# Software-pipeline rebalancing: loop seam moved to two peeled steps, LayerNorm/ReLU work regrouped, and the output evacuation split over two steps

A Trainium2 kernel in raw Bass, reviewed for correctness before it was run.

## The reference

~~~python
import numpy as np
import jax
import jax.numpy as jnp
def _softmax(x, axis=-1):
    return jax.nn.softmax(x, axis=axis)
def _gelu(x):
    return jax.nn.gelu(x, approximate=True)
def _silu(x):
    return jax.nn.silu(x)
def _sigmoid(x):
    return jax.nn.sigmoid(x)
def _layernorm(x, axis=-1, eps=1e-05):
    m = jnp.mean(x, axis=axis, keepdims=True)
    v = jnp.var(x, axis=axis, keepdims=True)
    return (x - m) / jnp.sqrt(v + eps)
def _scatter_add(tgt, idx, src, axis=0):
    return tgt.at[idx].add(src)
def _segment_sum(src, seg, n):
    return jax.ops.segment_sum(src, seg, n)
kernel_name = 'mk_adj_preln_d2_adj_r2_410171'
def setup_inputs(seed: int=0):
    np.random.seed(seed)
    _w = jnp.asarray
    def _rec_inputs():
        import jax
        import jax.numpy as jnp
        _gk = jax.random.key(seed)
        x = -0.0003929 + 0.9999 * jax.random.normal(jax.random.fold_in(_gk, 1), (8, 1024, 256), jnp.float32)
        _a = jax.random.bernoulli(jax.random.fold_in(_gk, 2), 0.00195312, (8, 1024, 1024))
        _a = jnp.logical_or(_a, jnp.swapaxes(_a, -1, -2))
        _a = jnp.logical_or(_a, jnp.eye(1024, dtype=bool))
        _af = _a.astype(jnp.float32)
        _af = _af * jax.random.uniform(jax.random.fold_in(_gk, 3), (8, 1024, 1024), jnp.float32, 0.05, 1)
        adj = _af
        return (x, adj)
    x, adj = _rec_inputs()
    def _L0_gnn_setup():
        import jax, jax.numpy as jnp
        import numpy as np
        B, N, C_IN, C_OUT = (8, 2048, 256, 256)
        key = jax.random.key(seed)
        k1, k2, k3, k4 = jax.random.split(key, 4)
        node_features = jax.random.normal(k1, (B, N, C_IN), dtype=jnp.float32)
        adj_matrix = jax.random.uniform(k2, (B, N, N), dtype=jnp.float32)
        W = jax.random.normal(k3, (C_IN, C_OUT), dtype=jnp.float32) / np.sqrt(C_IN)
        b = jax.random.normal(k4, (C_OUT,), dtype=jnp.float32) * 0.01
        return {'node_features': node_features, 'adj_matrix': adj_matrix, 'W': W, 'b': b}
    _L0_gnn_all = _L0_gnn_setup()
    _L0_gnn_in = {k: v for k, v in _L0_gnn_all.items() if k in ('W', 'b')}
    del _L0_gnn_all
    def _L1_gnn_setup():
        import jax, jax.numpy as jnp
        import numpy as np
        B, N, D = (8, 1024, 256)
        key = jax.random.key(seed)
        ks = jax.random.split(key, 8)
        scale = 0.5 / np.sqrt(D)
        x = jax.random.normal(ks[0], (B, N, D), dtype=jnp.float32)
        adj = jax.random.uniform(ks[1], (B, N, N), dtype=jnp.float32)
        Wq_w = jax.random.normal(ks[2], (D, D), dtype=jnp.float32) * scale
        Wk_w = jax.random.normal(ks[3], (D, D), dtype=jnp.float32) * scale
        Wv_w = jax.random.normal(ks[4], (D, D), dtype=jnp.float32) * scale
        Wq_b = jnp.zeros((D,), dtype=jnp.float32)
        Wk_b = jnp.zeros((D,), dtype=jnp.float32)
        Wv_b = jnp.zeros((D,), dtype=jnp.float32)
        return {'x': x, 'adj': adj, 'Wq_w': Wq_w, 'Wq_b': Wq_b, 'Wk_w': Wk_w, 'Wk_b': Wk_b, 'Wv_w': Wv_w, 'Wv_b': Wv_b}
    _L1_gnn_all = _L1_gnn_setup()
    _L1_gnn_in = {k: v for k, v in _L1_gnn_all.items() if k in ('Wq_w', 'Wq_b', 'Wk_w', 'Wk_b', 'Wv_w', 'Wv_b')}
    del _L1_gnn_all
    return {'x': x, 'adj': adj, 'L0_gnn_W': _L0_gnn_in['W'], 'L0_gnn_b': _L0_gnn_in['b'], 'L1_gnn_Wq_w': _L1_gnn_in['Wq_w'], 'L1_gnn_Wq_b': _L1_gnn_in['Wq_b'], 'L1_gnn_Wk_w': _L1_gnn_in['Wk_w'], 'L1_gnn_Wk_b': _L1_gnn_in['Wk_b'], 'L1_gnn_Wv_w': _L1_gnn_in['Wv_w'], 'L1_gnn_Wv_b': _L1_gnn_in['Wv_b']}
def reference(x, adj, L0_gnn_W, L0_gnn_b, L1_gnn_Wq_w, L1_gnn_Wq_b, L1_gnn_Wk_w, L1_gnn_Wk_b, L1_gnn_Wv_w, L1_gnn_Wv_b):
    import jax
    import jax.numpy as jnp
    def _L0_gnn_ref(node_features, adj_matrix, W, b):
        import jax, jax.numpy as jnp
        import numpy as np
        B, N, C_IN, C_OUT = (8, 2048, 256, 256)
        num_neighbours = adj_matrix.sum(axis=-1, keepdims=True)
        h = jnp.einsum('bni,io->bno', node_features, W) + b
        h = jnp.einsum('bnm,bmo->bno', adj_matrix, h)
        return h / num_neighbours
    def _L1_gnn_ref(x, adj, Wq_w, Wq_b, Wk_w, Wk_b, Wv_w, Wv_b):
        import jax, jax.numpy as jnp
        import numpy as np
        B, N, D = (8, 1024, 256)
        query = jnp.einsum('bnd,od->bno', x, Wq_w) + Wq_b
        keyt = jnp.einsum('bnd,od->bno', x, Wk_w) + Wk_b
        value = jnp.einsum('bnd,od->bno', x, Wv_w) + Wv_b
        weight = jnp.einsum('bqd,bkd->bqk', query, keyt)
        weight = adj * jnp.exp(weight)
        weight = weight / jnp.sum(weight, axis=2, keepdims=True)
        return jnp.einsum('bqk,bkd->bqd', weight, value)
    h = jnp.maximum(_layernorm(x, axis=-1), 0.0)
    x = x + _L0_gnn_ref(h, adj, L0_gnn_W, L0_gnn_b)
    h = jnp.maximum(_layernorm(x, axis=-1), 0.0)
    x = x + _L1_gnn_ref(h, adj, L1_gnn_Wq_w, L1_gnn_Wq_b, L1_gnn_Wk_w, L1_gnn_Wk_b, L1_gnn_Wv_w, L1_gnn_Wv_b)
    return x
_drawn_inputs = setup_inputs
def setup_inputs(seed=0):
    import zlib
    import numpy as np
    out = dict(_drawn_inputs(seed))
    spreads = {'L1_gnn_Wq_b': (0.0, 0.1), 'L1_gnn_Wk_b': (0.0, 0.8), 'L1_gnn_Wv_b': (0.0, 0.1)}
    factors = {'L0_gnn_b': 6.888}
    for name, (base, spread) in spreads.items():
        noise = np.random.default_rng([zlib.crc32(name.encode()), seed]).standard_normal(out[name].shape)
        drawn = base * np.exp(spread * noise) if base else spread * noise
        out[name] = jnp.asarray(drawn.astype(out[name].dtype))
    for name, factor in factors.items():
        out[name] = (out[name] * factor).astype(out[name].dtype)
    return out
~~~

## The kernel before

This version passed the check below.

~~~python
import concourse.bass as bass
from concourse import mybir
from contextlib import ExitStack
F32 = mybir.dt.float32
F32R = mybir.dt.float32r
ALU = mybir.AluOpType
ACT = mybir.ActivationFunctionType
AX = mybir.AxisListType
P = 128
EPS = 1e-5
def build(nc, x, adj, w0, b0, wq, bq, wk, bk, wv, bv, out):
    B, N, C = x.shape
    CH = C // P
    Q = 512
    NC = N // Q
    KT = N // P
    QT = Q // P
    TILES = NC * KT
    MH = N // Q
    VW = C + 2
    assert (CH, NC, KT, QT, TILES, MH) == (2, 2, 8, 4, 16, 2)
    LOOPS = B - 2
    adj_v = adj.rearrange("b (c r p) (h m) -> b c h p r m", c=NC, p=P, h=MH)
    x_v = x.rearrange("b (r p) d -> b p r d", p=P)
    out_v = out.rearrange("b (c r p) d -> b c p r d", c=NC, p=P)
    with ExitStack() as ctx:
        def sb(name, shape, dt=F32):
            return ctx.enter_context(nc.sbuf_tensor(name, shape, dt))
        def ps(name, shape):
            return ctx.enter_context(nc.psum_tensor(name, shape, F32))
        def sem(name):
            return ctx.enter_context(nc.semaphore(name))
        rows = sb("rows", [P, MH, QT, Q])
        a_t = sb("a_t", [P, NC, KT, Q])
        a_hi = sb("a_hi", [P, 2, Q], F32R)
        a_lo = sb("a_lo", [P, 2, Q], F32R)
        x_in = sb("x_in", [P, KT, C])
        xb = sb("xb", [P, KT, C])
        hf = sb("hf", [P, 2, C])
        h0_hi = sb("h0_hi", [P, KT, C], F32R)
        h0_lo = sb("h0_lo", [P, KT, C], F32R)
        g_hi = sb("g_hi", [P, CH, Q], F32R)
        g_lo = sb("g_lo", [P, CH, Q], F32R)
        scrap = sb("scrap", [P, Q])
        rsum = sb("rsum", [P, NC, MH, QT])
        rsum2 = sb("rsum2", [P, QT])
        rinv0 = sb("rinv0", [P, QT])
        x1 = sb("x1", [P, KT, C])
        h1 = sb("h1", [P, QT, C])
        ht_hi = sb("ht_hi", [P, CH, N], F32R)
        ht_lo = sb("ht_lo", [P, CH, N], F32R)
        z_hi = sb("z_hi", [P, CH, N], F32R)
        z_lo = sb("z_lo", [P, CH, N], F32R)
        v_hi = sb("v_hi", [P, KT, VW], F32R)
        v_lo = sb("v_lo", [P, KT, C], F32R)
        gk = sb("gk", [P, KT])
        pf = sb("pf", [P, Q])
        p_hi = sb("p_hi", [P, 2, Q], F32R)
        p_lo = sb("p_lo", [P, 2, Q], F32R)
        rinv1 = sb("rinv1", [P, QT])
        o_sb = sb("o_sb", [P, QT, C])
        st0 = sb("st0", [P, QT, 6])
        mv0 = sb("mv0", [P, NC, QT, 2])
        ve0 = sb("ve0", [P, NC, QT])
        nm0 = sb("nm0", [P, NC, QT])
        rstd0 = sb("rstd0", [P, NC, QT])
        nmr0 = sb("nmr0", [P, NC, QT])
        st1 = sb("st1", [P, 2, 6])
        mv1 = sb("mv1", [P, 2, 2, 2])
        ve1 = sb("ve1", [P, 2, 2])
        nm1 = sb("nm1", [P, 2, 2])
        rstd1 = sb("rstd1", [P, 2, 2])
        nmr1 = sb("nmr1", [P, 2, 2])
        ident = sb("ident", [P, P])
        ones = sb("ones", [P, P])
        mhalf = sb("mhalf", [P, QT])
        w_hi = sb("w_hi", [P, CH, C], F32R)
        w_lo = sb("w_lo", [P, CH, C], F32R)
        m_hi = sb("m_hi", [P, CH, C], F32R)
        m_lo = sb("m_lo", [P, CH, C], F32R)
        wv_hi = sb("wv_hi", [P, CH, VW], F32R)
        wv_lo = sb("wv_lo", [P, CH, VW], F32R)
        b0_all = sb("b0_all", [P, C])
        bv_all = sb("bv_all", [P, C])
        bqk = sb("bqk", [P, 2, CH])
        bprod = sb("bprod", [P, CH])
        bz = sb("bz", [P, CH])
        s0 = sb("s0", [P, 1])
        w_f = x1[:, 0:CH, :]
        wq_f = x1[:, CH:2 * CH, :]
        wk_f = x1[:, 2 * CH:3 * CH, :]
        wv_f = x1[:, 3 * CH:4 * CH, :]
        bank_t = ps("bank_t", [P, Q])
        bank_s = ps("bank_s", [P, Q])
        agg = ps("agg", [P, CH, Q])
        att = ps("att", [P, QT, Q])
        rows_in = [sem(f"rows_in{h}") for h in range(MH)]
        x_got = sem("x_got")
        weights_in = sem("weights_in")
        biases_in = sem("biases_in")
        stored = sem("stored")
        ident_zero = sem("ident_zero")
        ident_ready = sem("ident_ready")
        bprod_ready = sem("bprod_ready")
        setup_pe = sem("setup_pe")
        setup_dve = sem("setup_dve")
        weights_ready = sem("weights_ready")
        tr_done = sem("tr_done")
        ah_done = sem("ah_done")
        y_done = sem("y_done")
        ht_done = sem("ht_done")
        z_done = sem("z_done")
        v_done = sem("v_done")
        s_done = sem("s_done")
        pv_done = sem("pv_done")
        a_hi_ready = sem("a_hi_ready")
        a_t_ready = sem("a_t_ready")
        rsum_ready = sem("rsum_ready")
        exp_ready = sem("exp_ready")
        g_hi_ready = sem("g_hi_ready")
        ht_hi_ready = sem("ht_hi_ready")
        z_hi_ready = sem("z_hi_ready")
        v_hi_ready = sem("v_hi_ready")
        hf_ready = sem("hf_ready")
        h1_ready = sem("h1_ready")
        a_lo_ready = sem("a_lo_ready")
        p_ready = sem("p_ready")
        p_hi_ready = sem("p_hi_ready")
        p_lo_ready = sem("p_lo_ready")
        g_lo_ready = sem("g_lo_ready")
        rsum2_ready = sem("rsum2_ready")
        rinv0_ready = sem("rinv0_ready")
        ht_lo_ready = sem("ht_lo_ready")
        z_lo_ready = sem("z_lo_ready")
        v_lo_ready = sem("v_lo_ready")
        gk_ready = sem("gk_ready")
        h0_hi_ready = sem("h0_hi_ready")
        h0_ready = sem("h0_ready")
        x1_ready = sem("x1_ready")
        x1_tile = sem("x1_tile")
        bn0 = sem("bn0")
        mv0_ready = sem("mv0_ready")
        st0_ready = sem("st0_ready")
        bn1 = sem("bn1")
        mv1_ready = sem("mv1_ready")
        st1_ready = sem("st1_ready")
        rinv1_ready = sem("rinv1_ready")
        out_ready = sem("out_ready")
        pow0 = sem("pow0")
        ln0_ready = sem("ln0_ready")
        pow1 = sem("pow1")
        ln1_ready = sem("ln1_ready")
        xb_ready = sem("xb_ready")
        x1b_ready = sem("x1b_ready")
        def nth(per, batch, n, by=1):
            value = (batch * per + (n + 1)) * by
            return max(value, 0) if isinstance(value, int) else value
        def turns(eng, step, setup):
            setup()
            for s in range(TILES):
                step(-1, s, False, True, True, False)
            step(0, 0, True, True, True, False)
            with eng.Fori(0, LOOPS) as i:
                for s in range(1, TILES):
                    step(i, s, True, True, True, True)
                step(i + 1, 0, True, True, True, True)
            for s in range(1, TILES):
                step(B - 2, s, True, True, False, True)
            step(B - 1, 0, True, False, False, True)
            for s in range(1, TILES):
                step(B - 1, s, True, False, False, True)
            step(B, 0, False, False, False, True)
        def norm_steps(i, s, layer1, layer0):
            if s in (1, 2) and layer1:
                return i, 1, s - 1
            if s in (9, 10) and layer0:
                return i + 1, 0, s - 9
            return None
        def relu_steps(i, s, layer1, layer0):
            return norm_steps(i, s - 1, layer1, layer0)
        def prep_steps(i, s, layer1, layer0):
            if s == 4 and layer1:
                return i, 1
            if s == 12 and layer0:
                return i + 1, 0
            return None
        def h0_steps(i, s, layer0, after):
            if 10 <= s and after:
                return i + 2, s - 10
            if s < 2 and layer0:
                return i + 1, 6 + s
            return None
        block = ctx.enter_context(nc.Block())
        @block.sync
        def _(sp):
            def load_rows(a, c, h):
                sp.dma_start(rows[:, h], adj_v[a, c, h]).then_inc(rows_in[h], 16)
            def load_x(a):
                sp.dma_start(x_in[:, :, :], x_v[a]).then_inc(x_got, 16)
            def setup():
                load_x(0)
                load_rows(0, 0, 0)
                load_rows(0, 0, 1)
            def step(i, s, layer1, layer0, after, before):
                b, a = i, i + 1
                c, t = s // KT, s % KT
                if s == 4 and after:
                    sp.wait_ge(xb_ready, nth(NC, a, 1))
                    sp.wait_ge(hf_ready, nth(KT, a, KT - 1))
                    load_x(a + 1)
                if t in (3, 7) and (layer0 if c == 0 else after):
                    sp.wait_ge(tr_done, nth(TILES, a, s))
                    sp.wait_ge(rsum_ready, nth(TILES, a, s))
                    load_rows(a + c, 1 - c, t // QT)
                if t == 0 and (before if c == 0 else layer1):
                    ob = b - 1 if c == 0 else b
                    sp.wait_ge(out_ready, nth(NC, ob, 1 - c))
                    sp.dma_start(out_v[ob, 1 - c], o_sb[:, :, :]).then_inc(stored, 16)
            turns(sp, step, setup)
            sp.wait_ge(stored, nth(NC, B - 1, NC - 1, 16))
        @block.gpsimd
        def _(pool):
            def add_b0(a, c):
                pool.wait_ge(x_got, nth(1, a, 0, 16))
                pool.wait_ge(x1_ready, nth(4, a - 1, 2 * c + 1))
                pool.tensor_tensor(xb[:, QT * c:QT * c + QT], x_in[:, QT * c:QT * c + QT],
                                   b0_all[:, None, :].to_broadcast([P, QT, C]),
                                   ALU.add).then_inc(xb_ready, 1)
            def rstd_x(a, c):
                pool.wait_ge(st0_ready, nth(NC, a, c))
                pool.wait_ge(hf_ready, nth(KT, a - 1, QT * c + QT - 1))
                pool.tensor_tensor(rstd0[:, c], ve0[:, c], mhalf[:, 0:QT], ALU.pow).then_inc(pow0, 1)
                pool.wait_ge(pow0, nth(NC, a, c))
                pool.tensor_tensor(nmr0[:, c], nm0[:, c], rstd0[:, c], ALU.mult).then_inc(ln0_ready, 1)
            def setup():
                pool.memset(ident[:, :], 0.0).then_inc(ident_zero, 1)
                pool.memset(mhalf[:, :], -0.5)
                pool.wait_ge(ident_zero, 1)
                pool.affine_select(out=ident[:, :], in_=ident[:, :], compare_op=ALU.not_equal,
                                   fill=1.0, base=0, pattern=[[-1, P]],
                                   channel_multiplier=1).then_inc(ident_ready, 1)
                pool.wait_ge(ident_ready, 1)
                rstd_x(0, 0)
                rstd_x(0, 1)
                pool.wait_ge(biases_in, 4 * 16)
                add_b0(0, 0)
            def step(i, s, layer1, layer0, after, before):
                a = i + 1
                ready = relu_steps(i, s - 1, layer1, layer0)
                if ready:
                    n, c, pair = ready
                    r = QT * c + 2 * pair
                    pool.wait_ge(h1_ready, nth(KT, n, r + 1))
                    pool.tensor_tensor(x1[:, r:r + 2], x1[:, r:r + 2],
                                       bv_all[:, None, :].to_broadcast([P, 2, C]),
                                       ALU.add).then_inc(x1b_ready, 1)
                if s == 3 and layer0:
                    add_b0(a, 1)
                if s == 11 and after:
                    add_b0(a + 1, 0)
                if s == 6 and after:
                    rstd_x(a + 1, 0)
                if s == 13 and after:
                    rstd_x(a + 1, 1)
                norm = norm_steps(i, s, layer1, layer0)
                if norm:
                    n, c, pair = norm
                    pool.wait_ge(st1_ready, nth(4, n, 2 * c + pair))
                    pool.tensor_tensor(rstd1[:, pair], ve1[:, pair], mhalf[:, 0:2],
                                       ALU.pow).then_inc(pow1, 1)
                    pool.wait_ge(pow1, nth(4, n, 2 * c + pair))
                    pool.tensor_tensor(nmr1[:, pair], nm1[:, pair], rstd1[:, pair],
                                       ALU.mult).then_inc(ln1_ready, 1)
            turns(pool, step, setup)
        @block.scalar
        def _(act):
            def h0_relu(a, r):
                act.wait_ge(ln0_ready, nth(NC, a, r // QT))
                act.wait_ge(h0_ready, nth(KT, a, r - 2))
                act.activation(hf[:, r % 2], x_in[:, r], ACT.Relu,
                               bias=nmr0[:, r // QT, r % QT:r % QT + 1],
                               scale=rstd0[:, r // QT, r % QT:r % QT + 1]).then_inc(hf_ready, 1)
            def h1_relu(n, cc, pair):
                act.wait_ge(ln1_ready, nth(4, n, 2 * cc + pair))
                if pair == 0:
                    act.wait_ge(ht_done, nth(4, n, 2 * cc - 1))
                for k in range(2):
                    r = 2 * pair + k
                    act.activation(h1[:, r], x1[:, QT * cc + r], ACT.Relu,
                                   bias=nmr1[:, pair, k:k + 1],
                                   scale=rstd1[:, pair, k:k + 1]).then_inc(h1_ready, 1)
            def setup():
                for dst, src in ((w_f, w0), (wq_f, wq), (wk_f, wk), (wv_f, wv)):
                    act.dma_start(dst, src.rearrange("(t p) d -> p t d", p=P)).then_inc(weights_in, 16)
                act.dma_start(b0_all[:, :], b0.rearrange("(a d) -> a d", a=1)
                              .to_broadcast([P, C])).then_inc(biases_in, 16)
                act.dma_start(bv_all[:, :], bv.rearrange("(a d) -> a d", a=1)
                              .to_broadcast([P, C])).then_inc(biases_in, 16)
                with nc.allow_non_contiguous_dma(reason="two vectors of 256 down the partitions"):
                    act.dma_start(bqk[:, 0], bq.rearrange("(t p) -> p t", p=P)).then_inc(biases_in, 16)
                    act.dma_start(bqk[:, 1], bk.rearrange("(t p) -> p t", p=P)).then_inc(biases_in, 16)
                for r in range(6):
                    h0_relu(0, r)
            def step(i, s, layer1, layer0, after, before):
                b, a = i, i + 1
                c, t = s // KT, s % KT
                prep = prep_steps(i, s, layer1, layer0)
                if prep:
                    n, half = prep
                    cols = slice(Q * half, Q * half + Q)
                    for k, bank in enumerate((bank_t, bank_s)):
                        act.wait_ge(ht_done, nth(4, n, 2 * half + k))
                        act.activation(ht_hi[:, k, cols], bank[:, :], ACT.Copy).then_inc(ht_hi_ready, 1)
                    for k, bank in enumerate((bank_s, bank_t)):
                        act.wait_ge(z_done, nth(4, n, 2 * half + k))
                        act.activation(z_hi[:, k, cols], bank[:, :], ACT.Identity,
                                       bias=bz[:, k:k + 1]).then_inc(z_hi_ready, 1)
                    for k, bank in enumerate((bank_s, bank_t) * 2):
                        act.wait_ge(v_done, nth(KT, n, QT * half + k))
                        act.activation(v_hi[:, QT * half + k, 0:C], bank[:, 0:C],
                                       ACT.Copy).then_inc(v_hi_ready, 1)
                if layer1:
                    act.wait_ge(s_done, nth(TILES, b, s))
                    if t in (0, 4) and c == 0:
                        act.wait_ge(gk_ready, nth(KT, b, t + QT - 1))
                    act.activation(bank_s[:, :], bank_s[:, :], ACT.Exp,
                                   bias=gk[:, t:t + 1]).then_inc(exp_ready, 1)
                relu = relu_steps(i, s, layer1, layer0)
                if relu and relu[2]:
                    h1_relu(*relu)
                if t == 0 and (layer0 if c else layer1):
                    n = a if c else b
                    for k in range(CH):
                        if k == 0:
                            act.wait_ge(ah_done, nth(TILES, n, (s - 1) % TILES))
                        act.activation(g_hi[:, k], agg[:, k], ACT.Copy).then_inc(g_hi_ready, 1)
                if layer0:
                    act.wait_ge(p_ready, nth(TILES, a - 1, s))
                    act.wait_ge(tr_done, nth(TILES, a, s))
                    act.activation(a_t[:, c, t], bank_t[:, :], ACT.Copy).then_inc(a_t_ready, 1)
                    act.wait_ge(a_t_ready, nth(TILES, a, s))
                    act.activation(a_hi[:, s % 2], a_t[:, c, t], ACT.Copy).then_inc(a_hi_ready, 1)
                    if t % QT == 0:
                        act.wait_ge(rows_in[t // QT], nth(NC, a, c, 16))
                    if t == 0:
                        act.wait_ge(rsum2_ready, nth(NC, a - 1, c))
                    act.activation(scrap[:, :], rows[:, t // QT, t % QT], ACT.Copy,
                                   accum_out=rsum[:, c, t // QT, t % QT:t % QT + 1]).then_inc(rsum_ready, 1)
                if relu and not relu[2]:
                    h1_relu(*relu)
                h0 = h0_steps(i, s, layer0, after)
                if h0:
                    h0_relu(*h0)
            turns(act, step, setup)
        @block.vector
        def _(dve):
            def h0_split(a, r):
                dve.wait_ge(hf_ready, nth(KT, a, r))
                dve.wait_ge(ah_done, nth(TILES, a - 1, KT + r))
                dve.tensor_copy(h0_hi[:, r], hf[:, r % 2]).then_inc(h0_hi_ready, 1)
                dve.wait_ge(h0_hi_ready, nth(KT, a, r))
                dve.tensor_tensor(h0_lo[:, r], hf[:, r % 2], h0_hi[:, r],
                                  ALU.subtract).then_inc(h0_ready, 1)
            def stats_x(a, c):
                dve.wait_ge(x_got, nth(1, a, 0, 16))
                for r in range(QT):
                    dve.bn_stats(st0[:, r], x_in[:, QT * c + r]).then_inc(bn0, 1)
                dve.wait_ge(bn0, nth(KT, a, QT * c + QT - 1))
            def moments_x(a, c):
                for r in range(QT):
                    dve.bn_aggr(mv0[:, c, r], st0[:, r]).then_inc(mv0_ready, 1)
                dve.wait_ge(ln0_ready, nth(NC, a - 1, c))
                dve.wait_ge(mv0_ready, nth(KT, a, QT * c + QT - 1))
                dve.tensor_scalar(ve0[:, c], mv0[:, c, :, 1], EPS, None, ALU.add)
                dve.tensor_scalar(nm0[:, c], mv0[:, c, :, 0], -1.0, None, ALU.mult).then_inc(st0_ready, 1)
            links = [0]
            def link(ins):
                links[0] += 1
                ins.then_inc(setup_dve, 1)
                dve.wait_ge(setup_dve, links[0])
            def setup():
                for c in range(NC):
                    stats_x(0, c)
                    moments_x(0, c)
                for r in range(6):
                    h0_split(0, r)
                dve.memset(ones[:, :], 1.0)
                dve.memset(v_hi[:, :, C:VW].bitcast(F32), 1.0)
                dve.memset(wv_hi[:, :, C + 1:VW].bitcast(F32), 0.0)
                dve.memset(wv_lo[:, :, C + 1:VW].bitcast(F32), 0.0)
                dve.wait_ge(biases_in, 4 * 16)
                dve.wait_ge(weights_in, 4 * 16)
                dve.tensor_tensor(bprod[:, :], bqk[:, 0], bqk[:, 1], ALU.mult).then_inc(bprod_ready, 1)
                link(dve.tensor_copy(w_hi[:, :, :], w_f))
                dve.tensor_tensor(w_lo[:, :, :], w_f, w_hi[:, :, :], ALU.subtract)
                dve.wait_ge(setup_pe, 1)
                for k in range(CH):
                    link(dve.tensor_copy(m_hi[:, k], att[:, k, 0:C]))
                    dve.tensor_tensor(m_lo[:, k], att[:, k, 0:C], m_hi[:, k], ALU.subtract)
                    link(dve.tensor_copy(wv_hi[:, k, 0:C + 1], att[:, CH + k, 0:C + 1]))
                    dve.tensor_tensor(wv_lo[:, k, 0:C + 1], att[:, CH + k, 0:C + 1],
                                      wv_hi[:, k, 0:C + 1], ALU.subtract)
                link(dve.tensor_copy(bz[:, :], att[:, 0, C:C + CH]))
                dve.tensor_copy(s0[:, :], att[:, 0, C + CH:C + CH + 1]).then_inc(weights_ready, 1)
                dve.wait_ge(weights_ready, 1)
            def step(i, s, layer1, layer0, after, before):
                b, a = i, i + 1
                c, t = s // KT, s % KT
                prep = prep_steps(i, s, layer1, layer0)
                if prep:
                    n, half = prep
                    cols = slice(Q * half, Q * half + Q)
                    for k, bank in enumerate((bank_t, bank_s)):
                        dve.wait_ge(ht_hi_ready, nth(4, n, 2 * half + k))
                        dve.tensor_tensor(ht_lo[:, k, cols], bank[:, :], ht_hi[:, k, cols],
                                          ALU.subtract).then_inc(ht_lo_ready, 1)
                    for k, bank in enumerate((bank_s, bank_t)):
                        dve.wait_ge(z_hi_ready, nth(4, n, 2 * half + k))
                        dve.scalar_tensor_tensor(z_lo[:, k, cols], bank[:, :], bz[:, k:k + 1],
                                                 z_hi[:, k, cols], ALU.add,
                                                 ALU.subtract).then_inc(z_lo_ready, 1)
                    for k, bank in enumerate((bank_s, bank_t) * 2):
                        kt = QT * half + k
                        dve.wait_ge(v_hi_ready, nth(KT, n, kt))
                        dve.tensor_tensor(v_lo[:, kt], bank[:, 0:C], v_hi[:, kt, 0:C],
                                          ALU.subtract).then_inc(v_lo_ready, 1)
                        dve.tensor_scalar(gk[:, kt:kt + 1], bank[:, C:C + 1], s0[:, 0:1], None,
                                          ALU.add).then_inc(gk_ready, 1)
                if layer1:
                    dve.wait_ge(exp_ready, nth(TILES, b, s))
                    dve.wait_ge(a_t_ready, nth(TILES, b, s))
                    dve.wait_ge(p_lo_ready, nth(TILES, b, s - 1))
                    dve.tensor_tensor(pf[:, :], bank_s[:, :], a_t[:, c, t], ALU.mult).then_inc(p_ready, 1)
                norm = norm_steps(i, s, layer1, layer0)
                if norm:
                    n, cc, pair = norm
                    dve.wait_ge(y_done, nth(4, n, 2 * cc + pair))
                    dve.wait_ge(rinv0_ready, nth(NC, n, cc))
                    dve.wait_ge(xb_ready, nth(NC, n, cc))
                    for k in range(2):
                        r = 2 * pair + k
                        ins = dve.scalar_tensor_tensor(x1[:, QT * cc + r], bank_t[:, C * k:C * k + C],
                                                       rinv0[:, r:r + 1], xb[:, QT * cc + r],
                                                       ALU.mult, ALU.add)
                    ins.then_inc(x1_ready, 1)
                if layer1:
                    dve.wait_ge(p_ready, nth(TILES, b, s))
                    dve.tensor_copy(p_hi[:, s % 2], pf[:, :]).then_inc(p_hi_ready, 1)
                if norm:
                    dve.wait_ge(x1_ready, nth(4, n, 2 * cc + pair))
                    for k in range(2):
                        dve.bn_stats(st1[:, k], x1[:, QT * cc + 2 * pair + k]).then_inc(bn1, 1)
                    dve.wait_ge(bn1, nth(KT, n, QT * cc + 2 * pair + 1))
                if s in (6, 13) and after:
                    stats_x(a + 1, s // KT)
                if layer1:
                    dve.wait_ge(p_hi_ready, nth(TILES, b, s))
                    dve.tensor_tensor(p_lo[:, s % 2], pf[:, :], p_hi[:, s % 2],
                                      ALU.subtract).then_inc(p_lo_ready, 1)
                if t == 0 and (layer0 if c else layer1):
                    n = a if c else b
                    for k in range(CH):
                        dve.wait_ge(g_hi_ready, nth(4, n, 2 * (1 - c) + k))
                        dve.tensor_tensor(g_lo[:, k], agg[:, k], g_hi[:, k],
                                          ALU.subtract).then_inc(g_lo_ready, 1)
                if layer0:
                    dve.wait_ge(a_hi_ready, nth(TILES, a, s))
                    dve.tensor_tensor(a_lo[:, s % 2], a_t[:, c, t], a_hi[:, s % 2],
                                      ALU.subtract).then_inc(a_lo_ready, 1)
                if norm:
                    n, cc, pair = norm
                    for k in range(2):
                        dve.bn_aggr(mv1[:, pair, k], st1[:, k]).then_inc(mv1_ready, 1)
                    dve.wait_ge(mv1_ready, nth(KT, n, QT * cc + 2 * pair + 1))
                    dve.tensor_scalar(ve1[:, pair], mv1[:, pair, :, 1], EPS, None, ALU.add)
                    dve.tensor_scalar(nm1[:, pair], mv1[:, pair, :, 0], -1.0, None,
                                      ALU.mult).then_inc(st1_ready, 1)
                if s in (6, 13) and after:
                    moments_x(a + 1, s // KT)
                h0 = h0_steps(i, s, layer0, after)
                if h0:
                    h0_split(*h0)
                if t == 0 and (before if c == 0 else layer1):
                    ob = b - 1 if c == 0 else b
                    oc = 1 - c
                    dve.wait_ge(pv_done, nth(TILES, ob, (s - 1) % TILES))
                    dve.reciprocal(rinv1[:, :], att[:, :, C]).then_inc(rinv1_ready, 1)
                    dve.wait_ge(rinv1_ready, nth(NC, ob, oc))
                    dve.wait_ge(x1b_ready, nth(4, ob, 2 * oc + 1))
                    dve.wait_ge(stored, nth(NC, ob, oc - 1, 16))
                    for r in range(QT):
                        ins = dve.scalar_tensor_tensor(o_sb[:, r], att[:, r, 0:C], rinv1[:, r:r + 1],
                                                       x1[:, QT * oc + r], ALU.mult, ALU.add)
                    ins.then_inc(out_ready, 1)
                if t == 0 and (layer0 if c else layer1):
                    n = a if c else b
                    dve.wait_ge(rsum_ready, nth(TILES, n, (s - 1) % TILES))
                    dve.tensor_tensor(rsum2[:, :], rsum[:, 1 - c, 0], rsum[:, 1 - c, 1], ALU.add).then_inc(rsum2_ready, 1)
                    dve.wait_ge(rsum2_ready, nth(NC, n, 1 - c))
                    dve.reciprocal(rinv0[:, :], rsum2[:, :]).then_inc(rinv0_ready, 1)
            turns(dve, step, setup)
        @block.tensor
        def _(pe):
            def three(dst, l_hi, l_lo, r_hi, r_lo, start, stop):
                n = r_lo.shape[-1]
                pe.matmul(dst, l_hi, r_hi, start=start, stop=False)
                pe.matmul(dst[:, 0:n], l_hi, r_lo, start=False, stop=False)
                return pe.matmul(dst, l_lo, r_hi, start=False, stop=stop)
            def setup():
                pe.wait_ge(ident_ready, 1)
                pe.wait_ge(bprod_ready, 1)
                pe.wait_ge(biases_in, 4 * 16)
                pe.wait_ge(weights_in, 4 * 16)
                for k in range(CH):
                    ch = slice(P * k, P * k + P)
                    for o in range(CH):
                        pe.matmul(att[:, k, 0:C], wk_f[:, o, ch], wq_f[:, o, :],
                                  start=(o == 0), stop=(o == CH - 1))
                    for o in range(CH):
                        pe.transpose(att[:, CH + k, P * o:P * o + P], wv_f[:, o, ch], ident[:, :])
                    for o in range(CH):
                        pe.matmul(att[:, CH + k, C:C + 1], wk_f[:, o, ch], bqk[:, 0, o:o + 1],
                                  start=(o == 0), stop=(o == CH - 1))
                for k in range(CH):
                    for o in range(CH):
                        pe.matmul(att[:, 0, C + k:C + k + 1], wq_f[:, o, P * k:P * k + P],
                                  bqk[:, 1, o:o + 1], start=(o == 0), stop=(o == CH - 1))
                for o in range(CH):
                    mm = pe.matmul(att[:, 0, C + CH:C + CH + 1], ones[:, :], bprod[:, o:o + 1],
                                   start=(o == 0), stop=(o == CH - 1))
                mm.then_inc(setup_pe, 1)
                pe.wait_ge(weights_ready, 1)
            def step(i, s, layer1, layer0, after, before):
                b, a = i, i + 1
                c, t = s // KT, s % KT
                def free_t_of_transposes(n, tile):
                    pe.wait_ge(a_t_ready, nth(TILES, n, tile))
                def scores():
                    if prep:
                        pe.wait_ge(gk_ready, nth(KT, prep[0], QT * prep[1] + 2))
                    elif s == 0:
                        pe.wait_ge(p_ready, nth(TILES, b - 1, TILES - 1))
                    else:
                        pe.wait_ge(p_ready, nth(TILES, b, s - 1))
                    for k in range(CH):
                        mm = three(bank_s[:, :], z_hi[:, k, P * t:P * t + P], z_lo[:, k, P * t:P * t + P],
                                   ht_hi[:, k, Q * c:Q * c + Q], ht_lo[:, k, Q * c:Q * c + Q],
                                   k == 0, k == CH - 1)
                    mm.then_inc(s_done, 1)
                def aggregate(n, tile):
                    m = tile % KT
                    if m == 0:
                        pe.wait_ge(g_lo_ready, nth(4, n, 4 * (tile // KT) // 2 - 1))
                    if tile < KT:
                        pe.wait_ge(h0_ready, nth(KT, n, m))
                    pe.wait_ge(a_lo_ready, nth(TILES, n, tile))
                    for k in range(CH):
                        ch = slice(P * k, P * k + P)
                        mm = three(agg[:, k], h0_hi[:, m, ch], h0_lo[:, m, ch],
                                   a_hi[:, tile % 2], a_lo[:, tile % 2], m == 0, m == KT - 1)
                    mm.then_inc(ah_done, 1)
                def transposes():
                    if t % QT == 0:
                        pe.wait_ge(rows_in[t // QT], nth(NC, a, c, 16))
                    if norm:
                        pe.wait_ge(x1_ready, nth(4, norm[0], 2 * norm[1] + norm[2]))
                    elif prep:
                        pe.wait_ge(gk_ready, nth(KT, prep[0], QT * prep[1] + 3))
                    else:
                        free_t_of_transposes(a, s - 1)
                    h, m = t // QT, t % QT
                    for r in range(QT):
                        mm = pe.transpose(bank_t[:, P * r:P * r + P], rows[:, h, r, P * m:P * m + P],
                                          ident[:, :])
                    mm.then_inc(tr_done, 1)
                def values(n, tile):
                    kt = tile % KT
                    if kt == 0:
                        pe.wait_ge(out_ready, nth(NC, n, tile // KT - 1))
                    pe.wait_ge(p_lo_ready, nth(TILES, n, tile))
                    for r in range(QT):
                        q = slice(P * r, P * r + P)
                        mm = three(att[:, r, 0:VW], p_hi[:, tile % 2, q], p_lo[:, tile % 2, q],
                                   v_hi[:, kt], v_lo[:, kt], kt == 0, kt == KT - 1)
                    mm.then_inc(pv_done, 1)
                def y_pair(n, cc, pair):
                    pe.wait_ge(g_lo_ready, nth(4, n, 2 * cc + 1))
                    if layer0:
                        free_t_of_transposes(a, s - 1)
                    elif pair:
                        pe.wait_ge(x1_ready, nth(4, n, 2 * cc))
                    else:
                        free_t_of_transposes(n, TILES - 1)
                    for r in range(2):
                        q = slice(P * (2 * pair + r), P * (2 * pair + r) + P)
                        for k in range(CH):
                            mm = three(bank_t[:, C * r:C * r + C], g_hi[:, k, q], g_lo[:, k, q],
                                       w_hi[:, k], w_lo[:, k], k == 0, k == CH - 1)
                    mm.then_inc(y_done, 1)
                def prep_transposes(n, half):
                    pe.wait_ge(h1_ready, nth(KT, n, QT * half + QT - 1))
                    if layer0:
                        free_t_of_transposes(a, s - 1)
                    for k, bank in enumerate((bank_t, bank_s)):
                        if k and layer1:
                            pe.wait_ge(p_ready, nth(TILES, b, s - 1))
                        for r in range(QT):
                            mm = pe.transpose(bank[:, P * r:P * r + P], h1[:, r, P * k:P * k + P],
                                              ident[:, :])
                        mm.then_inc(ht_done, 1)
                def prep_z_and_v(n, half):
                    cols = slice(Q * half, Q * half + Q)
                    pe.wait_ge(ht_lo_ready, nth(4, n, 2 * half + 1))
                    for d, bank in enumerate((bank_s, bank_t)):
                        for k in range(CH):
                            dd = slice(P * d, P * d + P)
                            mm = three(bank[:, :], m_hi[:, k, dd], m_lo[:, k, dd],
                                       ht_hi[:, k, cols], ht_lo[:, k, cols], k == 0, k == CH - 1)
                        mm.then_inc(z_done, 1)
                    for r, bank in enumerate((bank_s, bank_t) * 2):
                        if r < 2:
                            pe.wait_ge(z_lo_ready, nth(4, n, 2 * half + r))
                        else:
                            pe.wait_ge(gk_ready, nth(KT, n, QT * half + r - 2))
                        kt = QT * half + r
                        for k in range(CH):
                            mm = three(bank[:, 0:VW], ht_hi[:, k, P * kt:P * kt + P],
                                       ht_lo[:, k, P * kt:P * kt + P], wv_hi[:, k], wv_lo[:, k],
                                       k == 0, k == CH - 1)
                        mm.then_inc(v_done, 1)
                norm = norm_steps(i, s, layer1, layer0)
                prep = prep_steps(i, s, layer1, layer0)
                late = (b - 1, TILES - 1) if s == 0 else (b, s - 1)
                has_late = before if s == 0 else layer1
                agg_of = (b, TILES - 1) if s == 0 else (a, s - 1)
                has_agg = layer1 if s == 0 else layer0
                if prep:
                    prep_transposes(*prep)
                    if has_late:
                        values(*late)
                    prep_z_and_v(*prep)
                if layer1:
                    scores()
                if norm:
                    y_pair(*norm)
                if has_agg:
                    aggregate(*agg_of)
                if layer0:
                    transposes()
                if has_late and not prep:
                    values(*late)
            turns(pe, step, setup)
_INS = ["x", "adj", "L0_gnn_W", "L0_gnn_b", "L1_gnn_Wq_w", "L1_gnn_Wq_b", "L1_gnn_Wk_w",
        "L1_gnn_Wk_b", "L1_gnn_Wv_w", "L1_gnn_Wv_b"]
def kernel(**inputs):
    import numpy as _np
    import concourse.bacc as _bacc
    from concourse.bass_utils import run_bass_kernel_spmd as _run
    nc = _bacc.Bacc("TRN2", target_bir_lowering=False, num_devices=1)
    arrays, args = {}, []
    for name in _INS:
        a = _np.ascontiguousarray(inputs[name])
        arrays[f"in_{name}_dram"] = a
        args.append(nc.dram_tensor(f"in_{name}_dram", a.shape, mybir.dt.from_np(a.dtype),
                                   kind="ExternalInput").ap())
    out = nc.dram_tensor("out_dram", inputs["x"].shape, F32, kind="ExternalOutput").ap()
    build(nc, *args, out)
    r = _run(nc, [arrays], core_ids=[0])
    return r.results[0]["out_dram"]
~~~

## The change

The change evens out the work per pipeline step. Result rows 0-1 are produced at `t == 0` and rows 2-3 at `t == 1`, so the store moves to `t == 1` and the loop is peeled by two steps instead of one. The h0 ReLU/split pairs move to steps 13-15 and 5, and the x statistics and rstd work to steps 7 and 11. The row-sum reciprocal and the pair-0 h1 ReLU are issued earlier in their step, so that consumers wait less.

~~~diff
--- before.py
+++ after.py
@@ -158,19 +158,23 @@
         def turns(eng, step, setup):
             setup()
             for s in range(TILES):
                 step(-1, s, False, True, True, False)
-            step(0, 0, True, True, True, False)
+            for s in range(2):
+                step(0, s, True, True, True, False)
             with eng.Fori(0, LOOPS) as i:
-                for s in range(1, TILES):
+                for s in range(2, TILES):
                     step(i, s, True, True, True, True)
-                step(i + 1, 0, True, True, True, True)
-            for s in range(1, TILES):
+                for s in range(2):
+                    step(i + 1, s, True, True, True, True)
+            for s in range(2, TILES):
                 step(B - 2, s, True, True, False, True)
-            step(B - 1, 0, True, False, False, True)
-            for s in range(1, TILES):
+            for s in range(2):
                 step(B - 1, s, True, False, False, True)
-            step(B, 0, False, False, False, True)
+            for s in range(2, TILES):
+                step(B - 1, s, True, False, False, True)
+            for s in range(2):
+                step(B, s, False, False, False, True)
         def norm_steps(i, s, layer1, layer0):
             if s in (1, 2) and layer1:
                 return i, 1, s - 1
             if s in (9, 10) and layer0:
@@ -184,13 +188,13 @@
             if s == 12 and layer0:
                 return i + 1, 0
             return None
         def h0_steps(i, s, layer0, after):
-            if 10 <= s and after:
-                return i + 2, s - 10
-            if s < 2 and layer0:
-                return i + 1, 6 + s
-            return None
+            if s >= 13 and after:
+                return [(i + 2, 2 * (s - 13) + k) for k in range(2)]
+            if s == 5 and layer0:
+                return [(i + 1, 6 + k) for k in range(2)]
+            return []
         block = ctx.enter_context(nc.Block())
         @block.sync
         def _(sp):
             def load_rows(a, c, h):
@@ -203,17 +207,17 @@
                 load_rows(0, 0, 1)
             def step(i, s, layer1, layer0, after, before):
                 b, a = i, i + 1
                 c, t = s // KT, s % KT
-                if s == 4 and after:
+                if s == 5 and after:
                     sp.wait_ge(xb_ready, nth(NC, a, 1))
                     sp.wait_ge(hf_ready, nth(KT, a, KT - 1))
                     load_x(a + 1)
                 if t in (3, 7) and (layer0 if c == 0 else after):
                     sp.wait_ge(tr_done, nth(TILES, a, s))
                     sp.wait_ge(rsum_ready, nth(TILES, a, s))
                     load_rows(a + c, 1 - c, t // QT)
-                if t == 0 and (before if c == 0 else layer1):
+                if t == 1 and (before if c == 0 else layer1):
                     ob = b - 1 if c == 0 else b
                     sp.wait_ge(out_ready, nth(NC, ob, 1 - c))
                     sp.dma_start(out_v[ob, 1 - c], o_sb[:, :, :]).then_inc(stored, 16)
             turns(sp, step, setup)
@@ -245,8 +249,12 @@
                 pool.wait_ge(biases_in, 4 * 16)
                 add_b0(0, 0)
             def step(i, s, layer1, layer0, after, before):
                 a = i + 1
+                if s == 7 and after:
+                    rstd_x(a + 1, 0)
+                if s == 11 and after:
+                    rstd_x(a + 1, 1)
                 ready = relu_steps(i, s - 1, layer1, layer0)
                 if ready:
                     n, c, pair = ready
                     r = QT * c + 2 * pair
@@ -257,12 +265,8 @@
                 if s == 3 and layer0:
                     add_b0(a, 1)
                 if s == 11 and after:
                     add_b0(a + 1, 0)
-                if s == 6 and after:
-                    rstd_x(a + 1, 0)
-                if s == 13 and after:
-                    rstd_x(a + 1, 1)
                 norm = norm_steps(i, s, layer1, layer0)
                 if norm:
                     n, c, pair = norm
                     pool.wait_ge(st1_ready, nth(4, n, 2 * c + pair))
@@ -325,10 +329,12 @@
                         act.wait_ge(gk_ready, nth(KT, b, t + QT - 1))
                     act.activation(bank_s[:, :], bank_s[:, :], ACT.Exp,
                                    bias=gk[:, t:t + 1]).then_inc(exp_ready, 1)
                 relu = relu_steps(i, s, layer1, layer0)
-                if relu and relu[2]:
+                if relu:
                     h1_relu(*relu)
+                for h0 in h0_steps(i, s, layer0, after):
+                    h0_relu(*h0)
                 if t == 0 and (layer0 if c else layer1):
                     n = a if c else b
                     for k in range(CH):
                         if k == 0:
@@ -345,13 +351,8 @@
                     if t == 0:
                         act.wait_ge(rsum2_ready, nth(NC, a - 1, c))
                     act.activation(scrap[:, :], rows[:, t // QT, t % QT], ACT.Copy,
                                    accum_out=rsum[:, c, t // QT, t % QT:t % QT + 1]).then_inc(rsum_ready, 1)
-                if relu and not relu[2]:
-                    h1_relu(*relu)
-                h0 = h0_steps(i, s, layer0, after)
-                if h0:
-                    h0_relu(*h0)
             turns(act, step, setup)
         @block.vector
         def _(dve):
             def h0_split(a, r):
@@ -372,8 +373,13 @@
                 dve.wait_ge(ln0_ready, nth(NC, a - 1, c))
                 dve.wait_ge(mv0_ready, nth(KT, a, QT * c + QT - 1))
                 dve.tensor_scalar(ve0[:, c], mv0[:, c, :, 1], EPS, None, ALU.add)
                 dve.tensor_scalar(nm0[:, c], mv0[:, c, :, 0], -1.0, None, ALU.mult).then_inc(st0_ready, 1)
+            def result_rows(oc, r0):
+                for r in (r0, r0 + 1):
+                    ins = dve.scalar_tensor_tensor(o_sb[:, r], att[:, r, 0:C], rinv1[:, r:r + 1],
+                                                   x1[:, QT * oc + r], ALU.mult, ALU.add)
+                return ins
             links = [0]
             def link(ins):
                 links[0] += 1
                 ins.then_inc(setup_dve, 1)
@@ -425,8 +431,14 @@
                         dve.tensor_tensor(v_lo[:, kt], bank[:, 0:C], v_hi[:, kt, 0:C],
                                           ALU.subtract).then_inc(v_lo_ready, 1)
                         dve.tensor_scalar(gk[:, kt:kt + 1], bank[:, C:C + 1], s0[:, 0:1], None,
                                           ALU.add).then_inc(gk_ready, 1)
+                if t == 0 and (layer0 if c else layer1):
+                    n = a if c else b
+                    dve.wait_ge(rsum_ready, nth(TILES, n, (s - 1) % TILES))
+                    dve.tensor_tensor(rsum2[:, :], rsum[:, 1 - c, 0], rsum[:, 1 - c, 1], ALU.add).then_inc(rsum2_ready, 1)
+                    dve.wait_ge(rsum2_ready, nth(NC, n, 1 - c))
+                    dve.reciprocal(rinv0[:, :], rsum2[:, :]).then_inc(rinv0_ready, 1)
                 if layer1:
                     dve.wait_ge(exp_ready, nth(TILES, b, s))
                     dve.wait_ge(a_t_ready, nth(TILES, b, s))
                     dve.wait_ge(p_lo_ready, nth(TILES, b, s - 1))
@@ -442,17 +454,19 @@
                         ins = dve.scalar_tensor_tensor(x1[:, QT * cc + r], bank_t[:, C * k:C * k + C],
                                                        rinv0[:, r:r + 1], xb[:, QT * cc + r],
                                                        ALU.mult, ALU.add)
                     ins.then_inc(x1_ready, 1)
+                if t == 1 and (before if c == 0 else layer1):
+                    result_rows(0 if c else 1, 2).then_inc(out_ready, 1)
                 if layer1:
                     dve.wait_ge(p_ready, nth(TILES, b, s))
                     dve.tensor_copy(p_hi[:, s % 2], pf[:, :]).then_inc(p_hi_ready, 1)
                 if norm:
                     dve.wait_ge(x1_ready, nth(4, n, 2 * cc + pair))
                     for k in range(2):
                         dve.bn_stats(st1[:, k], x1[:, QT * cc + 2 * pair + k]).then_inc(bn1, 1)
                     dve.wait_ge(bn1, nth(KT, n, QT * cc + 2 * pair + 1))
-                if s in (6, 13) and after:
+                if s in (7, 11) and after:
                     stats_x(a + 1, s // KT)
                 if layer1:
                     dve.wait_ge(p_hi_ready, nth(TILES, b, s))
                     dve.tensor_tensor(p_lo[:, s % 2], pf[:, :], p_hi[:, s % 2],
@@ -474,31 +488,20 @@
                     dve.wait_ge(mv1_ready, nth(KT, n, QT * cc + 2 * pair + 1))
                     dve.tensor_scalar(ve1[:, pair], mv1[:, pair, :, 1], EPS, None, ALU.add)
                     dve.tensor_scalar(nm1[:, pair], mv1[:, pair, :, 0], -1.0, None,
                                       ALU.mult).then_inc(st1_ready, 1)
-                if s in (6, 13) and after:
+                if s in (7, 11) and after:
                     moments_x(a + 1, s // KT)
-                h0 = h0_steps(i, s, layer0, after)
-                if h0:
+                for h0 in h0_steps(i, s, layer0, after):
                     h0_split(*h0)
                 if t == 0 and (before if c == 0 else layer1):
-                    ob = b - 1 if c == 0 else b
-                    oc = 1 - c
+                    ob, oc = (b, 0) if c else (b - 1, 1)
                     dve.wait_ge(pv_done, nth(TILES, ob, (s - 1) % TILES))
                     dve.reciprocal(rinv1[:, :], att[:, :, C]).then_inc(rinv1_ready, 1)
                     dve.wait_ge(rinv1_ready, nth(NC, ob, oc))
                     dve.wait_ge(x1b_ready, nth(4, ob, 2 * oc + 1))
-                    dve.wait_ge(stored, nth(NC, ob, oc - 1, 16))
-                    for r in range(QT):
-                        ins = dve.scalar_tensor_tensor(o_sb[:, r], att[:, r, 0:C], rinv1[:, r:r + 1],
-                                                       x1[:, QT * oc + r], ALU.mult, ALU.add)
-                    ins.then_inc(out_ready, 1)
-                if t == 0 and (layer0 if c else layer1):
-                    n = a if c else b
-                    dve.wait_ge(rsum_ready, nth(TILES, n, (s - 1) % TILES))
-                    dve.tensor_tensor(rsum2[:, :], rsum[:, 1 - c, 0], rsum[:, 1 - c, 1], ALU.add).then_inc(rsum2_ready, 1)
-                    dve.wait_ge(rsum2_ready, nth(NC, n, 1 - c))
-                    dve.reciprocal(rinv0[:, :], rsum2[:, :]).then_inc(rinv0_ready, 1)
+                    dve.wait_ge(stored, nth(NC, ob, oc, 16))
+                    result_rows(oc, 0)
             turns(dve, step, setup)
         @block.tensor
         def _(pe):
             def three(dst, l_hi, l_lo, r_hi, r_lo, start, stop):
~~~

## The check

The check is the build for the chip, then a run in the instruction-level simulator with its race detector on. The run must end, and the outputs must be finite and agree with the reference within bounds. The ways it can end:

A. it passes
B. a data race: two accesses to the same memory (SBUF, PSUM or DRAM) that nothing orders, a PSUM bank conflict among them
C. a semaphore race: a wait that different increments can meet, or an increment or clear that is not ordered with a wait and can change what the wait sees
D. deadlock or hang: instructions wait on each other for ever, whether the build finds the cycle, the simulator stops, or the run times out
E. NaN or inf turns up in an output or on the way
F. wrong values: finite, but they differ from the reference by more than the check allows
G. a read of memory that was never written or still holds another tile's data, or an access out of bounds
H. the build refuses the kernel: no space, an operand or instruction that the hardware rules do not allow, or a check of the builder such as low-precision accumulation
I. the chip stops the program with an error

## The review, before the run

Least trusted place: the handshake on `o_sb` between DVE and SP, because both its split and its wait value changed.

**o_sb / stored / out_ready.** DVE writes `o_sb` and SP stores it. SP waits `out_ready` before the DMA, and DVE waits `stored` before overwriting.
- `nth(per, batch, n, by)` is `(batch*per + n + 1)*by`. The old wait `nth(NC, ob, oc - 1, 16)` equals `(2*ob + oc)*16`, meaning every store before this one. For the first result that is 0.
- The new wait is `dve.wait_ge(stored, nth(NC, ob, oc, 16))`, which equals `(2*ob + oc + 1)*16`. That count includes the store of the result about to be written.

First trip through it:
- At step(0, 0), `t == 0` and `c == 0`, but `before` is False, so the block is skipped.
- At step(0, 8), the loop's first trip, `c == 1` and `layer1` is True, so `ob, oc = (0, 0)`. DVE waits `stored >= 16`.
- `stored` is incremented only by `sp.dma_start(out_v[ob, 1 - c], ...)`. Its first issue is SP step(0, 9), after `sp.wait_ge(out_ready, nth(NC, 0, 0))`, that is `out_ready >= 1`.
- `out_ready` is incremented only by `result_rows(0 if c else 1, 2).then_inc(out_ready, 1)`, which DVE reaches at step(0, 9), behind the blocked wait.

DVE waits for SP and SP waits for DVE, with `stored` = 0 and `out_ready` = 0. No other increment of either semaphore exists. The remaining engines then drain: ACT lacks `p_ready` for tile 9, PE lacks `a_lo_ready`, and nothing finishes. The right bound here is still `oc - 1`.

**Anything failing before step(0, 8)?**
- `hf` (2 slots): `h0_relu` waits `h0_ready` for row r-2. Pairs at 13, 14, 15 and 5 give rows 0-7 in order, matching the DVE order. Safe.
- `h0_hi`/`h0_lo`: `h0_split` waits `ah_done` of tile `KT + r`. Rows 4-5 at s=15 need tiles 12-13, aggregated at steps 13-14. Rows 6-7 at s=5 are ready before tile 6 is aggregated at step 7. Safe.
- `x_in`: the load at s=5 waits `xb_ready` for half 1 (pool, s=3) and all eight `hf_ready`. Stats at s=7 wait `x_got`. Safe.
- `st0`/`ve0`/`rstd0`: stats at s=7 and s=11 use `s // KT` = 0 and 1. Pool waits `st0_ready` and the old `hf_ready`. `h0_relu` rows 4-5 at s=15 find `ln0_ready` set by s=11. Safe.
- Pool at s=11 runs `rstd_x` before the x1 bias add. It needs DVE step 11 and the old `hf_ready`, and neither waits on that add. No cycle.
- `h1`: pair 0 at s=2/10 waits `ln1_ready` from the previous step's pool work and the earlier `ht_done`. Safe.
- `rsum2`/`rinv0` earlier in DVE: needs `rsum_ready` of tile s-1, which ACT finished without needing this step. `rinv0` readers are at s=1,2,9,10 on the same engine, behind its wait for `rinv0_ready`, and its wait for `x1_ready` follows them before the next reciprocal. Safe for `rsum2` and `rinv0` themselves.
- `x1` against delayed rows 2-3: at s=9 the norm writes `x1[:, 0:2]` and the result reads `x1[:, 2:4]`. At s=1 it is 4:6 against 6:8. Disjoint.
- `att`: `values` for a new group waits `out_ready`, now incremented after rows 2-3, so PE cannot overwrite them early. No new PSUM bank sharing appears.
- Seam: steps 0-1 peeled and 2-15 in the loop cover every (batch, step) once on each engine, so the totals agree.

Shapes, dtypes and SBUF allocation are unchanged, so the build has nothing new to refuse. The arithmetic is unchanged, so there is no numeric route to failure.

The skill page "Debugging Trainium Hangs" names an unsatisfiable set of semaphore waits as a usual cause of a kernel-level hang, and this is one.

A 1%, B 1.5%, C 1%, D 95%, E 0.3%, F 0.5%, G 0.3%, H 0.3%, I 0.1%.

Forecast: D

## The result

The version deadlocked.

~~~text
DeadlockException: Deadlock detected!
simulate(): machine quiescent with 17 timeline(s) still parked — deadlock:
  core 0 I-1670: parked on SemWait { wait: SyncWait { sync_type: semaphore, id: 105, ant_name: Some("stored"), wait_mode: sem_ge_reg, wait_value: None, wait_reg: Some("DVE_tmp_1667") }, receive_overhead_ns: 7 }
  core 0 I-1671: parked on DeviceAcquire { device: Engine { engine: DVE, component: WAIT_STAGE }, role: OTHER, parts: DeviceParts { mask: 65535, mode: 0 } }
  core 0 I-1673: parked on DeviceAcquire { device: Engine { engine: DVE, component: WAIT_STAGE }, role: OTHER, parts: DeviceParts { mask: 65535, mode: 0 } }
  core 0 I-274: parked on SemWait { wait: SyncWait { sync_type: semaphore, id: 150, ant_name: Some("st1_ready"), wait_mode: sem_ge_reg, wait_value: None, wait_reg: Some("Pool_tmp_271") }, receive_overhead_ns: 35 }
  core 0 I-276: parked on DeviceAcquire { device: Engine { engine: Pool, component: WAIT_STAGE }, role: OTHER, parts: DeviceParts { mask: 65535, mode: 0 } }
  core 0 I-278: parked on DeviceAcquire { device: Engine { engine: Pool, component: WAIT_STAGE }, role: OTHER, parts: DeviceParts { mask: 65535, mode: 0 } }
  core 0 I-3205: parked on DeviceAcquire { device: Engine { engine: PE, component: WAIT_STAGE }, role: OTHER, parts: DeviceParts { mask: 65535, mode: 0 } }
  core 0 I-3205: parked on SemWait { wait: SyncWait { sync_type: semaphore, id: 143, ant_name: Some("x1_ready"), wait_mode: sem_ge_reg, wait_value: None, wait_reg: Some("PE_tmp_3202") }, receive_overhead_ns: 29 }
  core 0 I-3206: parked on DeviceAcquire { device: Engine { engine: PE, component: WAIT_STAGE }, role: OTHER, parts: DeviceParts { mask: 65535, mode: 0 } }
  core 0 I-3207: parked on DeviceAcquire { device: Engine { engine: PE, component: WAIT_STAGE }, role: OTHER, parts: DeviceParts { mask: 65535, mode: 0 } }
  core 0 I-3208: parked on DeviceAcquire { device: Engine { engine: PE, component: WAIT_STAGE }, role: OTHER, parts: DeviceParts { mask: 65535, mode: 0 } }
  core 0 I-4674: parked on SemWait { wait: SyncWait { sync_type: semaphore, id: 152, ant_name: Some("out_ready"), wait_mode: sem_ge_reg, wait_value: None, wait_reg: Some("SP_tmp_118") }, receive_overhead_ns: 0 }
  core 0 I-4715: parked on DeviceAcquire { device: Engine { engine: PE, component: WAIT_STAGE }, role: OTHER, parts: DeviceParts { mask: 65535, mode: 0 } }
  core 0 I-725: parked on SemWait { wait: SyncWait { sync_type: semaphore, id: 131, ant_name: Some("p_ready"), wait_mode: sem_ge_reg, wait_value: None, wait_reg: Some("Activation_tmp_719") }, receive_overhead_ns: 4 }
[cut]
~~~

## Why

The fault is one wait value in DVE's result block, `dve.wait_ge(stored, nth(NC, ob, oc, 16))`. Before the change it read `nth(NC, ob, oc - 1, 16)`.

**Arithmetic.** With `nth(per, batch, n, by)` = `(batch * per + (n + 1)) * by`, the old value is `(2*ob + oc)*16`, which counts every store before this result. The new value is `(2*ob + oc + 1)*16`, which also counts the store of the result about to be written. For the first result, `ob, oc = (0, 0)`, the bound goes from 0 to 16.

**Code order.**
- At step(0, 0) `before` is False, so DVE skips the block. Its first execution is at step(0, 8), in the loop's first trip. It is the last thing DVE does in that step: it waits for `stored >= 16` and then runs `result_rows(oc, 0)`.
- `out_ready` is incremented in one place only, `result_rows(0 if c else 1, 2).then_inc(out_ready, 1)`. DVE first reaches it at step(0, 9), behind the blocked wait.
- SP first reaches its output store at step(0, 9). There it waits for `out_ready >= 1` and then issues the only DMA that increments `stored`.

So DVE waits for a store that SP has not issued, and SP waits for an increment that lies after DVE's wait. Both counts are 0.

**The message.** DVE is parked on `stored` and SP on `out_ready`. Both waits take their value from a register, as expected inside the `Fori`. The other engines stall on DVE's step 9:
- ACT waits `p_ready` for tile 9 before its `a_t` copy.
- Pool waits `st1_ready` for the norm pair.
- PE gets through `y_pair` and the aggregate of tile 8, because DVE had incremented `g_lo_ready`, and `a_lo_ready` for that tile, before it blocked. PE then waits `x1_ready` in `transposes()`.

The `DeviceAcquire` lines for DVE, Pool and PE are consistent with later instructions queued behind those waits.

**Split or value.** The value alone closes the cycle. With the old single-step layout it would still come before the increment that lets SP store. With the old value, the first wait is for 0. The next, at step(1, 0), is for 16, and the store it needs can be issued once DVE has passed step(0, 9).

**Repair.** None is shown. The smallest is to restore the earlier bound (not run):

~~~python
dve.wait_ge(stored, nth(NC, ob, oc - 1, 16))
~~~

This cures the cycle. It still protects `o_sb`: rows 0-1 are overwritten only after the previous store has landed, and rows 2-3 follow on the same engine. The two-step peel, the regrouped `h0_steps` and ReLU pairs, the moved x statistics and rstd, and the earlier `rinv0` take no part in the cycle.

**Not settled.** The run stopped in the first loop trip. It does not show whether the rest of the change would then pass the race detector and the value comparison. The tool's list is also cut.

## On a chip

Yes: by the code, the semaphore wait on DVE can never be met, so a chip would hang as the simulator did. The skill page "Debugging Trainium Hangs" lists an unsatisfiable set of semaphore waits among the kernel-level causes of a hang; no chip run is shown.

## The review in hindsight

The review was right, and one step decided it. It expanded `nth(NC, ob, oc, 16)` to `(2*ob + oc + 1)*16`, found the first execution at step(0, 8), and placed the only `out_ready` increment at step(0, 9), behind the wait. The tool's parked waits on `stored` and `out_ready` are exactly that pair.

One detail is wrong: "PE lacks `a_lo_ready`". DVE issues the `a_lo` subtraction of tile 8 before the result block in step 8, so PE's aggregate in step 9 has what it needs. PE is parked on `x1_ready`, which `transposes()` waits for when `norm` is set. Following PE's step 9 in code order (`scores`, `y_pair`, `aggregate`, `transposes`) would have shown this. It does not affect the forecast.

## What to carry to other kernels

When a change edits the wait that guards reuse of a buffer, expand the expression for the first use. A single buffer may wait only for uses before the current one, so where the semaphore counts only the releases of those uses, as `stored` does here, the first bound must be 0. If the bound counts the release that the waiting code itself makes possible, the cycle is closed on the first trip. When a producer is split over two steps, list where the ready increment now stands and check that no wait ahead of it depends on that same increment, as opposed to one from an earlier use.
